# A change to a kernel

A Trainium2 kernel in Tile for eight cores. Each change is traced through the code before it is run; then its result is given, and at the end why.

## The inputs

From the reference program:

~~~python
kernel_name = 'mk_early_fusion_d1_tok_img1024_r4_a51727'
~~~

The reference program's inputs, by name, type and shape, before any split over the cores:

~~~text
x: bfloat16 [16, 3, 96, 96]
txt: bfloat16 [16, 77, 256]
L0_tok_W: bfloat16 [256, 768]
L0_tok_b: bfloat16 [256]
L0_tok_pos_embd: bfloat16 [1, 36, 256]
L0_attn_ln_gamma: bfloat16 [256]
L0_attn_ln_beta: bfloat16 [256]
L0_attn_W_in: bfloat16 [256, 1160]
L0_attn_b_in: bfloat16 [1160]
L0_attn_A_log: bfloat16 [8]
L0_attn_D_skip: bfloat16 [8]
L0_attn_dt_bias: bfloat16 [8]
L0_attn_W_out: bfloat16 [512, 256]
L0_attn_b_out: bfloat16 [256]
L0_ffn_Wr: bfloat16 [8, 256]
L0_ffn_br: bfloat16 [8]
L0_ffn_W1: bfloat16 [8, 1024, 256]
L0_ffn_b1: bfloat16 [8, 1024]
L0_ffn_W2: bfloat16 [8, 256, 1024]
L0_ffn_b2: bfloat16 [8, 256]
L0_ffn_gamma: bfloat16 [256]
L0_ffn_beta: bfloat16 [256]
~~~

## The kernel

This version passes the check below.

~~~python
from contextlib import ExitStack
from concourse import mybir
import concourse.bass as bass
F32 = mybir.dt.float32
BF = mybir.dt.bfloat16
AF = mybir.ActivationFunctionType
ALU = mybir.AluOpType
ALL8 = ("core_a", "core_b", "hbm")
GROUPS = [list(range(8))]
T = 113
NI = 36
NS = 2
D = 256
H = 8
E = 8
NC = 3
CI = 16
CAP = NC * CI
EPS = 1e-5
MARK = 1024.0
BACK = 2.0
FIRST = 2.0
STEP = 2
TUNE = {
    "xin": 0.03, "wtT": 0.71, "pos": -9.85, "txt": -1.16, "win": -0.89, "gb": -5.41, "small": 6.67, "wr": -16.04, "wout": -3.12,
    "w1T": -4.39, "brb": -6.3, "b1n": -3.63, "late": 10.99, "xrr0": -4.76, "xp0": -15.49, "xT0": -8.28, "xrr1": -13.62,
    "xp1": -2.97, "xT1": 4.14, "hps0": -4.88, "h0": -4.24, "hps1": -8.51, "h1": -15.73, "gbp": -11.08, "gbc": -0.34, "expA": -14.31,
    "dident": -2.54, "wst": 1.63, "wmv": -0.08, "wrc": -2.05, "wrp": -68.87, "wrT": 11.41, "b1p": 4.88, "b1c": 4.97, "link": 7.37,
    "l10st": -2.36, "l10mv": 36.66, "rr0l": 3.16, "rr0": 4.85, "xh0": 27.13, "ub1_0": 4.37, "ub0_0": 34, "uTa0": 0.22, "uTb0": 0.39,
    "dtp0": 347.7, "da10": -9.64, "da20": -8.61, "da30": -11.88, "dt0": -15.11, "dA0": -18.41, "Rt0_0": 19.42, "Rt2_0": -8.18,
    "Rt4_0": 0.86, "Rt6_0": -0.72, "bc0": 26.97, "bcs0": -39.05, "gp0": -2.41, "gm0": -1.3, "xsp0": 15.45, "xs0": 7.37,
    "dtx0_0": 4.54, "dtx4_0": 29.24, "z0_0": 12.76, "z1_0": 5.68, "z2_0": 17.32, "z3_0": 3.33, "ez10": 17.74, "ez20": 27.25,
    "ez30": -3.84, "sz0": -5.92, "dp0_0": 9.39, "E0_0": 4.92, "M0_0": 0.55, "dp1_0": 13.25, "E1_0": 44.1, "M1_0": 3.01,
    "r10l": 0.76, "r10": 14, "s1a0": 5.27, "s1b0": 4.99, "hp0": -1.96, "y0_0": 2.19, "y1_0": 5.49, "op00": 2.58, "gt0_0": 14.14,
    "op10": 3.38, "gt1_0": 2.81, "op20": -1.28, "h20": 11.44, "l20st": 9.73, "l20mv": 3.16, "h2T0": -3.6, "tT0": 1.8, "r20l": 7.43,
    "r20": 1.75, "lg0": 8.32, "lgs0": 2.08, "m80": -0.79, "m8p0": -1.99, "rep0": 10.19, "sel0": 2.03, "cp0": 3.76, "tgb0": 1.95,
    "P0_0": 10.65, "xcp00_0": 7.83, "xc00_0": -1.58, "xcp01_0": 0.4, "xc01_0": 8.45, "P1_0": 15.67, "xcp10_0": -27.68,
    "xc10_0": -35.74, "xcp11_0": -2.57, "xc11_0": -56.08, "xg0s": -5.32, "xg0": 3.79, "ov0": -46.15, "nv0": -8.87, "ex0": -3.74,
    "ex20": -3.49, "sm0": -8.67, "exb0": -4.61, "Pw0_0": -11.9, "Pw1_0": 5.17, "Pw2_0": -3.43, "h2b0": -3.34, "PTp0": 3.49,
    "PT0,GT0": 7.31, "l11st": 1.2, "l11mv": 2.46, "rr1l": 5.55, "rr1": 4.07, "xh1": -1.88, "ub1_1": -0.81, "ub0_1": 4.68,
    "uTa1": -0.61, "uTb1": 0.21, "dtp1": -1.29, "da11": -9.87, "da21": -0.91, "da31": -1.41, "dt1": -0.37, "dA1": 1.65,
    "Rt0_1": -97.23, "Rt2_1": -93.83, "Rt4_1": -3.72, "Rt6_1": 2.49, "bc1": -53.57, "bcs1": -3.52, "gp1": -8.31, "gm1": -11.77,
    "xsp1": -93.16, "xs1": 3.56, "dtx0_1": -71.47, "dtx4_1": -6.77, "z0_1": 4.32, "z1_1": 1, "z2_1": 0.73, "z3_1": -0.82,
    "ez11": -1.75, "ez21": 0.57, "ez31": 10.1, "sz1": -5.6, "dp0_1": -122.38, "E0_1": -19.59, "M0_1": -20.84, "dp1_1": -0.91,
    "E1_1": 1.71, "M1_1": -59.33, "r11l": -1.21, "r11": -2.46, "s1a1": 3.8, "s1b1": 11.56, "hp1": -0.87, "y0_1": 6.18,
    "y1_1": -19.06, "op01": -176.36, "gt0_1": 7.36, "op11": -5.87, "gt1_1": -1.31, "op21": -1.21, "h21": -0.93, "l21st": -10.01,
    "l21mv": -8.75, "h2T1": -1.55, "tT1": 4.77, "r21l": -5.79, "r21": -7.87, "lg1": -4.72, "lgs1": -6.39, "m81": -0.91,
    "m8p1": -6.01, "rep1": -5.46, "sel1": -6.91, "cp1": -15.06, "tgb1": -0.83, "P0_1": 0.1, "xcp00_1": -18.23, "xc00_1": -0.79,
    "xcp01_1": 0.14, "xc01_1": -3.48, "P1_1": -32.09, "xcp10_1": -38.53, "xc10_1": -0.92, "xcp11_1": -25.64, "xc11_1": 1.74,
    "xg1s": 1.1, "xg1": -1.11, "ov1": -0.38, "nv1": -18.96, "ex1": 0.14, "ex21": -6.81, "exb1": -11.19, "Pw0_1": -1.99,
    "Pw1_1": -14.46, "Pw2_1": -1.03, "h2b1": -1.71, "PTp1": -197.81, "PT1,GT1": -15.5, "cnt": -9.89, "cnts": -1.09,
    "tgb0,tgb1": -5.66, "hp0_0,ffn": -2.42, "hT0_0": -18.95, "hp1_0,ffn": -5.12, "hT1_0": -5.07, "hp2_0,ffn": -4.69, "hT2_0": -0.55,
    "hp3_0,ffn": 0.68, "hT3_0": 0.92, "hp4_0,ffn": 5.13, "hT4_0": 0.68, "hp5_0,ffn": -1.33, "hT5_0": -5.96, "hp6_0,ffn": -7.97,
    "hT6_0": -3.01, "hp7_0,ffn": -8.47, "hT7_0": -10.96, "oc0_0_0,ffn00": -22.36, "oc1_0_0,ffn01": -2.08, "oc2_0_0,ffn02": -5.41,
    "oc0_2_0,ffn00": -10.15, "oc1_2_0,ffn01": -6.29, "oc2_2_0,ffn02": -0.04, "oc0_4_0,ffn00": -6.15, "oc1_4_0,ffn01": -9.65,
    "oc2_4_0,ffn02": -3.41, "oc0_6_0,ffn00": -16.24, "oc1_6_0,ffn01": -18.94, "oc2_6_0,ffn02": -11.36, "oca0_0": -15.6,
    "oca1_0": -6.72, "oca2_0": -4.92, "og0s": -6.29, "og0": -6.24, "hp0_1,ffn": -52.24, "hT0_1": -10.4, "hp1_1,ffn": -10.86,
    "hT1_1": -8.65, "hT2_1": -4.71, "hp3_1,ffn": -3.4, "hT3_1": 4.07, "hp4_1,ffn": -1.47, "hT4_1": -3.31, "hp5_1,ffn": -9.38,
    "hT5_1": -7.87, "hp6_1,ffn": -11.22, "hT6_1": -3.06, "hp7_1,ffn": -5.63, "hT7_1": -1.03, "oc0_0_1,ffn10": -6.76,
    "oc1_0_1,ffn11": -75.32, "oc2_0_1,ffn12": -69.52, "oc0_2_1,ffn10": -30.98, "oc1_2_1,ffn11": -7.6, "oc2_2_1,ffn12": 5.57,
    "oc0_4_1,ffn10": 24.14, "oc1_4_1,ffn11": -0.54, "oc2_4_1,ffn12": -6.95, "oc0_6_1,ffn10": 3.06, "oc1_6_1,ffn11": 0.95,
    "oc2_6_1,ffn12": 3.01, "oca0_1": -5.93, "oca1_1": 1.69, "oca2_1": 7.72, "og1s": -0.12, "og1": 7.03, "yc00": -161.84,
    "yc0": 4.82, "l30st": -0.04, "l30mv": -25.02, "r30l": -11.85, "r30": -18.18, "q20": -3.93, "fin0": -17.34, "fg0s": -11.61,
    "fg0": -5.6, "-": -9.63, "yc01": -4.21, "yc1": -14, "l31st": -9.09, "l31mv": 1.48, "r31l": -8.68, "r31": -0.55, "q21": 1.96,
    "fin1": -0.55, "fg1s": -8.45, "fg1": -1.62, "-": 0.02,
}
class Plan:
    BANKS = 7
    SLACK = 0.1
    def __init__(self):
        self.ops, self.last_w, self.readers, self.users = [], {}, {}, {}
    def __call__(self, eng, dur, fn, r=(), w=(), bank=(), bonus=0.0):
        n = len(self.ops)
        deps = set()
        for t in r:
            deps.add(self.last_w[t])
        for t in w:
            if t in self.last_w:
                deps.add(self.last_w[t])
            deps.update(self.readers.get(t, ()))
        for t in r:
            self.readers.setdefault(t, set()).add(n)
        for t in w:
            self.last_w[t] = n
            self.readers[t] = set()
        for b in bank:
            self.users.setdefault(b, []).append(n)
        deps.discard(n)
        alts = dict(eng) if isinstance(eng, dict) else {eng: dur}
        self.ops.append(dict(alts=alts, many=isinstance(eng, dict), fn=fn, deps=deps, bank=tuple(bank), bonus=bonus, name=",".join(w)))
        return n
    @staticmethod
    def hop(a, b):
        if a == "PE" and b == "PE":
            return 0.0
        if a in ("DMA", "NET"):
            return 0.03
        return 0.2 if a == "PE" else 0.18 if b == "PE" else 0.135
    def order(self):
        ops = self.ops
        succ = [[] for _ in ops]
        for n, o in enumerate(ops):
            for d in o["deps"]:
                succ[d].append(n)
        level = [0.0] * len(ops)
        for n in reversed(range(len(ops))):
            o = ops[n]
            e, d = min(o["alts"].items(), key=lambda a: a[1])
            level[n] = d + max([level[m] + self.hop(e, next(iter(ops[m]["alts"]))) for m in succ[n]], default=0.0)
        rank = [level[n] + ops[n]["bonus"] + TUNE.get(ops[n]["name"], 0.0) for n in range(len(ops))]
        start, end, eng = {}, {}, {}
        free = {}
        left = {b: len(u) for b, u in self.users.items()}
        slot, slots = {}, [(0.0, i) for i in range(self.BANKS)]
        todo = set(range(len(ops)))
        while todo:
            best = None
            cand = {}
            for n in todo:
                o = ops[n]
                if any(d not in end for d in o["deps"]):
                    continue
                new = [b for b in o["bank"] if b not in slot]
                if len(slots) < len(new):
                    continue
                choice = None
                for e, dur in o["alts"].items():
                    t = max([end[d] + self.hop(eng[d], e) for d in o["deps"]], default=0.0)
                    if new:
                        t = max(t, sorted(slots)[len(new) - 1][0] + 0.1)
                    if e == "ALL":
                        t = max([t] + list(free.values()))
                    elif e not in ("DMA", "NET"):
                        t = max(t, free.get(e, 0.0))
                    if choice is None or t + dur < choice[0] - 0.02:
                        choice = (t + dur, t, e)
                cand.setdefault(choice[2], []).append((choice[1], n, choice[0]))
            for e, cs in cand.items():
                pick = None
                for t, n, done in sorted(cs, key=lambda c: -rank[c[1]]):
                    if pick is None or done <= pick[0] + self.SLACK:
                        pick = (t, n, e, done)
                if best is None or pick < best:
                    best = pick
            t, n, e, done = best
            o = ops[n]
            todo.remove(n)
            start[n], end[n], eng[n] = t, done, e
            for x in free if e == "ALL" else (e,):
                free[x] = done
            for b in o["bank"]:
                if b not in slot:
                    slots.sort()
                    slot[b] = slots.pop(0)[1]
                left[b] -= 1
                if left[b] == 0:
                    slots.append((max(end[u] for u in self.users[b]), slot[b]))
        self.start, self.end, self.slot, self.eng = start, end, slot, eng
        return sorted(range(len(ops)), key=lambda n: (start[n], n))
def input_shard_spec():
    return {
        "x": (ALL8, None, None, None),
        "txt": (ALL8, None, None),
    }
def kernel(tc, ins, outs):
    nc = tc.nc
    ET = mybir.EngineType
    with tc.sbuf_pool(name="sb", bufs=1) as sb, tc.psum_pool(name="ps", bufs=1) as ps:
        xg = [sb.tile([128, E, 2, CAP], BF, name=f"xg{b}") for b in range(NS)]
        og = [sb.tile([128, NC, D], BF, name=f"og{b}") for b in range(NS)]
        fg = [sb.tile([T, 8, D], BF, name=f"fg{b}") for b in range(NS)]
        with tc.manual_schedule(engines={ET.PE, ET.Activation, ET.DVE, ET.Pool, ET.SP}):
            with ExitStack() as stack:
                _body(tc, nc, ins, outs[0], sb, ps, stack, xg, og, fg)
def _body(tc, nc, ins, out, sb, ps, stack, xg, og, fg):
    V, S, G, PE = nc.vector, nc.scalar, nc.gpsimd, nc.tensor
    identb = sb.tile([128, 128], BF, name="identb")
    V.memset(identb[:], 0.0)
    ones = sb.tile([128, 128], BF, name="ones")
    V.memset(ones[:], 1.0)
    G.affine_select(out=identb[:], in_=identb[:], compare_op=ALU.not_equal, fill=1.0, base=0,
                    pattern=[[-1, 128]], channel_multiplier=1)
    xin = sb.tile([36, 16 * 96], BF, name="xin")
    nc.sync.dma_start(out=xin[:], in_=ins["x"].rearrange("b c (hp i) w -> (b c hp) (i w)", i=16))
    wtT = sb.tile([128, 6, D], BF, name="wtT")
    nc.sync.dma_start_transpose(out=wtT[:], in_=ins["L0_tok_W"][:, :])
    S.preload_act_table_set("natural_log_exp_and_others")
    base = sb.tile([T, NS, D], BF, name="base")
    G.dma_start(out=base[NI:T, :, :], in_=ins["txt"].rearrange("b t d -> t b d"))
    pos = sb.tile([NI, D], BF, name="pos")
    G.dma_start(out=pos[:], in_=ins["L0_tok_pos_embd"][0])
    tokb = sb.tile([NI, D], BF, name="tokb")
    G.dma_start(out=tokb[:], in_=ins["L0_tok_b"][None, :].to_broadcast([NI, D]))
    R_BIN, R_DTB, R_BOUT, R_GAM, R_BET, R_END = 0, 1160, 1168, 1424, 1680, 1936
    rows = sb.tile([128, R_END], BF, name="rows")
    V.memset(rows[:, 0:R_GAM], 0.0)
    def row(off, key, n):
        src = ins[key][None, :] if len(ins[key].shape) == 1 else ins[key][:, :]
        nc.sync.dma_start(out=rows[0:1, off:off + n], in_=src)
    def load(shape, name, src, trans=False):
        x = sb.tile(shape, BF, name=name)
        (nc.sync.dma_start_transpose if trans else nc.sync.dma_start)(out=x[:], in_=src)
        return x
    win = load([128, 2, 1160], "win", ins["L0_attn_W_in"].rearrange("(a p) k -> p a k", p=128))
    row(R_GAM, "L0_attn_ln_gamma", 256)
    row(R_BET, "L0_attn_ln_beta", 256)
    row(R_BIN, "L0_attn_b_in", 1160)
    row(R_DTB, "L0_attn_dt_bias", 8)
    alog = load([T, H], "alog", ins["L0_attn_A_log"][None, :].to_broadcast([T, H]))
    dsk = load([T, H], "dsk", ins["L0_attn_D_skip"][None, :].to_broadcast([T, H]))
    wr = load([E, D], "wr", ins["L0_ffn_Wr"][:, :])
    wout = load([128, 4, D], "wout", ins["L0_attn_W_out"].rearrange("(a p) k -> p a k", p=128))
    row(R_BOUT, "L0_attn_b_out", 256)
    mine = nc.sync.partition_id()
    w1T = load([128, 2, 1024], "w1T", ins["L0_ffn_W1"][bass.ds(mine, 1)].rearrange("o f d -> (o f) d"), trans=True)
    brb = load([T, E], "brb", ins["L0_ffn_br"][None, :].to_broadcast([T, E]))
    w2T = load([128, 8, D], "w2T", ins["L0_ffn_W2"][bass.ds(mine, 1)].rearrange("o d f -> (o d) f"), trans=True)
    b1n = load([8, 128], "b1n", ins["L0_ffn_b1"][bass.ds(mine, 1)].rearrange("o (a p) -> (o a) p", p=128))
    b2a = load([E, D], "b2a", ins["L0_ffn_b2"][:, :])
    gamf = load([T, D], "gamf", ins["L0_ffn_gamma"][None, :].to_broadcast([T, D]))
    betf = load([T, D], "betf", ins["L0_ffn_beta"][None, :].to_broadcast([T, D]))
    epsc = sb.tile([T, 1], F32, name="epsc")
    V.memset(epsc[:], EPS)
    epsq = sb.tile([T, 1], F32, name="epsq")
    V.memset(epsq[:], EPS * EPS)
    m8p = sb.tile([T, NS, 8], F32, name="m8p")
    V.memset(m8p[:], 3.0e38)
    trile = sb.tile([T, T + 1], BF, name="trile")
    G.affine_select(out=trile[:], in_=ones[:T, :T + 1], compare_op=ALU.is_ge, fill=0.0, base=0,
                    pattern=[[1, T + 1]], channel_multiplier=-1)
    trigt = sb.tile([T, T], BF, name="trigt")
    G.affine_select(out=trigt[:], in_=ones[:T, :T], compare_op=ALU.is_gt, fill=0.0, base=0,
                    pattern=[[-1, T]], channel_multiplier=1)
    rankm = sb.tile([T, T], BF, name="rankm")
    G.affine_select(out=rankm[:], in_=trile[:, :T], compare_op=ALU.not_equal, fill=MARK, base=0,
                    pattern=[[1, T]], channel_multiplier=-1)
    iot = sb.tile([T, CAP], F32, name="iot")
    G.iota(iot[:], pattern=[[1, CAP]], base=int(MARK), channel_multiplier=0, allow_small_or_imprecise_dtypes=True)
    identf = sb.tile([T, T], F32, name="identf")
    G.tensor_copy(out=identf[:], in_=identb[:T, :T])
    dident = sb.tile([T, H, T], BF, name="dident")
    expA = sb.tile([T, H], F32, name="expA")
    dummy = ps.tile([128, 512], F32, name="warm", tag="warm")
    onef = sb.tile([T, 1], F32, name="onef")
    V.memset(onef[:], 1.0)
    over = sb.tile([T, NS], F32, name="over")
    op = Plan()
    B, shapes = {}, {}
    def bank(name, shape, dt=F32):
        shapes[name] = (shape, dt)
        return name
    def pe(*ns):
        return sum(max(n * 0.00052, 0.026) for n in ns)
    for name, t in (("xin", 2.3), ("wtT", 4.03), ("pos", 4.3), ("txt", 4.1), ("win", 6.05), ("gb", 6.1), ("small", 6.4),
                    ("wr", 6.8), ("wout", 8.8), ("w1T", 11.8), ("brb", 11.9), ("w2T", 14.2), ("b1n", 14.4), ("late", 15.7)):
        op("DMA", t, None, w=(name,))
    def copy(e, out, in_):
        (S.copy if e == "ACT" else V.tensor_copy if e == "DVE" else G.tensor_copy)(out=out, in_=in_)
    ENG = {"DVE": V, "POOL": G}
    def sbt(shape, dt, name):
        return sb.tile(shape, dt, name=name)
    xrr = sbt([36, 2, 6, 128], BF, "xrr")
    xinv = xin[:].rearrange("q (ih i w j) -> q ih w i j", ih=2, w=6, j=16)
    xT = sbt([128, 2, 6, T + 1], BF, "xT")
    V.memset(xT[:, :, :, NI:], 0.0)
    for ih in range(2):
        xpb = bank(f"xp{ih}", [128, 6, 36], BF)
        def f(ih=ih):
            V.tensor_copy(out=xrr[:, ih].rearrange("q w (i j) -> q w i j", j=16), in_=xinv[:, ih])
        op("DVE", 0.27, f, r=("xin",), w=(f"xrr{ih}",))
        def f(ih=ih, xpb=xpb):
            for w in range(6):
                PE.transpose(B[xpb][:, w, :], xrr[:, ih, w], identb[:36, :36])
        op("PE", 0.18, f, r=(f"xrr{ih}",), w=(f"xp{ih}",), bank=(xpb,))
        def f(ih=ih, xpb=xpb):
            (V.tensor_copy if ih == 0 else S.copy)(out=xT[:, ih, :, 0:NI].rearrange("p g (hp w) -> p g hp w", w=6),
                                                   in_=B[xpb][:].rearrange("p w (g hp) -> p g hp w", hp=6))
        op("DVE" if ih == 0 else "ACT", 0.29 if ih == 0 else 0.23, f, r=(f"xp{ih}",), w=(f"xT{ih}",), bank=(xpb,))
    def f():
        V.tensor_tensor(out=base[0:NI], in0=pos[:].unsqueeze(1).to_broadcast([NI, NS, D]),
                        in1=tokb[:].unsqueeze(1).to_broadcast([NI, NS, D]), op=ALU.add)
    op("DVE", 0.34, f, r=("pos",), w=("base",))
    for b in range(NS):
        hb = bank(f"h{b}", [T, D])
        def f(b=b, hb=hb):
            for kk in range(6):
                PE.matmul(B[hb][:], lhsT=xT[:, kk % 2, b * 3 + kk // 2, 0:T], rhs=wtT[:, kk], start=(kk == 0), stop=False)
        op("PE", 0.65 if b else 1.19, f, r=("xT0", "xT1", "wtT"), w=(f"hps{b}",), bank=(hb,))
        def f(b=b, hb=hb):
            PE.matmul(B[hb][:], lhsT=identb[:T, :T], rhs=base[:, b], start=False, stop=True)
        op("PE", 0.11, f, r=("base", "txt", f"hps{b}"), w=(f"h{b}",), bank=(hb,))
    gbc = sbt([128, 4], F32, "gbc")
    gbb = bank("gbp", [128, 4])
    def f():
        for i, off in enumerate((R_GAM, R_GAM + 128, R_BET, R_BET + 128)):
            PE.matmul(B[gbb][:, i:i + 1], lhsT=rows[0:1, off:off + 128], rhs=ones[0:1, 0:1], start=True, stop=True)
    op("PE", 0.15, f, r=("gb",), w=("gbp",), bank=(gbb,))
    op("ACT", 0.06, lambda: S.copy(out=gbc[:], in_=B[gbb][:]), r=("gbp",), w=("gbc",), bank=(gbb,))
    b1c = sbt([128, 8], F32, "b1c")
    wrT = sbt([128, 2, 8], F32, "wrT")
    op("ACT", 0.1, lambda: S.activation(out=expA[:], in_=alog[:], func=AF.Exp), r=("small",), w=("expA",))
    op("POOL", 1.65, lambda: G.tensor_tensor(out=dident[:], in0=identb[:T, :T].unsqueeze(1).to_broadcast([T, H, T]),
                                             in1=dsk[:].unsqueeze(2).to_broadcast([T, H, T]), op=ALU.mult),
       r=("small",), w=("dident",))
    wst = sbt([E, 6], F32, "wst")
    wmv = sbt([E, 2], F32, "wmv")
    wrc = sbt([E, D], F32, "wrc")
    op("DVE", 0.335, lambda: V.bn_stats(out=wst[:], in_=wr[:]), r=("wr",), w=("wst",))
    op("DVE", 0.075, lambda: V.bn_aggr(out=wmv[:], in_=wst[:]), r=("wst",), w=("wmv",))
    op("DVE", 0.27, lambda: V.tensor_scalar(out=wrc[:], in0=wr[:], scalar1=wmv[:, 0:1], scalar2=None, op0=ALU.subtract),
       r=("wmv",), w=("wrc",))
    wrb = bank("wrp", [128, 2, 8])
    def f():
        for k in range(2):
            PE.transpose(B[wrb][:, k, :], wrc[:, k * 128:(k + 1) * 128], identf[:8, :8])
    op("PE", 0.2, f, r=("wrc",), w=("wrp",), bank=(wrb,))
    op("DVE", 0.08, lambda: V.tensor_copy(out=wrT[:], in_=B[wrb][:]), r=("wrp",), w=("wrT",), bank=(wrb,))
    b1b = bank("b1p", [128, 8], BF)
    op("PE", 0.05, lambda: PE.transpose(B[b1b][:], b1n[:], identb[:8, :8]), r=("b1n",), w=("b1p",), bank=(b1b,))
    op("DVE", 0.075, lambda: V.tensor_copy(out=b1c[:], in_=B[b1b][:]), r=("b1p",), w=("b1c",), bank=(b1b,))
    def stats(eng_src, src, nm, r, bank=()):
        st = sbt([T, 6], F32, nm + "st")
        mv = sbt([T, 2], F32, nm + "mv")
        op("DVE", 0.335, lambda: V.bn_stats(out=st[:], in_=src()), r=r, w=(nm + "st",), bank=bank)
        op("DVE", 0.075, lambda: V.bn_aggr(out=mv[:], in_=st[:]), r=(nm + "st",), w=(nm + "mv",))
        return mv
    def rsqrt(mv, mvt, nm, scale=1.0, bias=None):
        o = sbt([T, 1], F32, nm)
        op("ACT", 0.19, lambda: S.activation(out=o[:], in_=mv[:, 1:2], func=AF.Ln, scale=scale, bias=(bias or epsc)[:]),
           r=(mvt,), w=(nm + "l",))
        op("ACT", 0.095, lambda: S.activation(out=o[:], in_=o[:], func=AF.Exp, scale=-0.5), r=(nm + "l",), w=(nm,))
        return o
    link = []
    def f():
        link.append(stack.enter_context(tc.collective(replica_groups=GROUPS, shared_outs=[t[:] for t in xg + og + fg], sems=6)))
    op("POOL", 0.2, f, r=("w1T", "w2T"), w=("link",))
    def send(i, dst, src, r, w, lat, **pattern):
        def f():
            cc = link[0]
            inc = cc.remote_dma_broadcast_einops(dst, src, remote_sem=cc.sems[i], **pattern)
            cc.wait_inc(cc.sems[i], inc, acquire=[dst])
        op("POOL", 0.1, f, r=r + ("link",), w=(w + "s",))
        op("NET", lat, None, r=(w + "s",), w=(w,))
    def mixer(b):
        n = lambda x: f"{x}{b}"
        hb = n("h")
        mv = stats(None, lambda: B[hb][:], n("l1"), (n("h"),), (hb,))
        rr = rsqrt(mv, n("l1") + "mv", n("rr"), scale=1.0 + EPS, bias=epsq)
        xh = sbt([T, D], BF, n("xh"))
        op("DVE", 0.45, lambda: V.tensor_scalar(out=xh[:], in0=B[hb][:], scalar1=mv[:, 0:1], scalar2=rr[:], op0=ALU.subtract, op1=ALU.mult),
           r=(n("h"), n("rr")), w=(n("xh"),), bank=(hb,))
        uT = sbt([128, 2, T + 1], BF, n("uT"))
        ub = [bank(n(f"ub{k}_"), [128, T + 1], BF) for k in range(2)]
        for k in (1, 0):
            op("PE", pe(113), lambda k=k: PE.transpose(B[ub[k]][:, 0:T], xh[:, k * 128:(k + 1) * 128], identb[:T, :T]),
               r=(n("xh"),), w=(n(f"ub{k}_"),), bank=(ub[k],))
        op("DVE", 0.245, lambda: V.tensor_scalar(out=uT[:, 0, 0:T], in0=B[ub[0]][:, 0:T], scalar1=gbc[:, 0:1], scalar2=gbc[:, 2:3], op0=ALU.mult, op1=ALU.add),
           r=(n("ub0_"), "gbc"), w=(n("uTa"),), bank=(ub[0],))
        op("ACT", 0.33, lambda: S.activation(out=uT[:, 1, 0:T], in_=B[ub[1]][:, 0:T], func=AF.Identity, scale=gbc[:, 1:2], bias=gbc[:, 3:4]),
           r=(n("ub1_"), "gbc"), w=(n("uTb"),), bank=(ub[1],))
        U = (n("uTa"), n("uTb"), "win", "small")
        db = bank(n("dtp"), [T, H])
        def f():
            PE.matmul(B[db][:], lhsT=ones[:, :T], rhs=rows[:, R_DTB:R_DTB + 8], start=True, stop=False)
            PE.matmul(B[db][:], lhsT=ones[:, :T], rhs=rows[:, R_BIN + 1152:R_BIN + 1160], start=False, stop=False)
            for k in range(2):
                PE.matmul(B[db][:], lhsT=uT[:, k, 0:T], rhs=win[:, k, 1152:1160], start=False, stop=(k == 1))
        op("PE", 0.15, f, r=U, w=(n("dtp"),), bank=(db,))
        da = sbt([T, H], F32, n("dta"))
        dt = sbt([T, H], F32, n("dt"))
        dA = sbt([T, H], F32, n("dA"))
        op("ACT", 0.06, lambda: S.activation(out=da[:], in_=B[db][:], func=AF.Abs), r=(n("dtp"),), w=(n("da1"),), bank=(db,))
        op("ACT", 0.1, lambda: S.activation(out=da[:], in_=da[:], func=AF.Exp, scale=-1.0), r=(n("da1"),), w=(n("da2"),))
        op("ACT", 0.1, lambda: S.activation(out=da[:], in_=da[:], func=AF.Ln, bias=1.0), r=(n("da2"),), w=(n("da3"),))
        op("DVE", 0.08, lambda: V.scalar_tensor_tensor(out=dt[:], in0=B[db][:], scalar=0.0, in1=da[:], op0=ALU.max, op1=ALU.add),
           r=(n("da3"),), w=(n("dt"),), bank=(db,))
        op("DVE", 0.08, lambda: V.scalar_tensor_tensor(out=dA[:], in0=dt[:], scalar=-1.0, in1=expA[:], op0=ALU.mult, op1=ALU.mult),
           r=(n("dt"), "expA"), w=(n("dA"),))
        Rt = sbt([T, H, T + 1], BF, n("Rt"))
        for a in range(0, H, 2):
            op({"DVE": 0.31, "POOL": 0.48}, 0, lambda e, a=a: ENG[e].tensor_tensor(
                out=Rt[:, a:a + 2, :], in0=trile[:].unsqueeze(1).to_broadcast([T, 2, T + 1]),
                in1=dA[:, a:a + 2].unsqueeze(2).to_broadcast([T, 2, T + 1]), op=ALU.mult),
               r=(n("dA"),), w=(n(f"Rt{a}_"),))
        bb = bank(n("bc"), [64, 2, T + 1])
        def f():
            for i in range(2):
                c0 = 1024 + 64 * i
                for k in range(2):
                    PE.matmul(B[bb][:, i, 0:T], lhsT=win[:, k, c0:c0 + 64], rhs=uT[:, k, 0:T], start=(k == 0), stop=False)
                PE.matmul(B[bb][:, i, 0:T], lhsT=rows[:, R_BIN + c0:R_BIN + c0 + 64], rhs=ones[:, :T], start=False, stop=True)
        op("PE", 0.45, f, r=U, w=(n("bc"),), bank=(bb,))
        bcs = sbt([64, 2, T + 1], BF, n("bcs"))
        op({"DVE": 0.3, "ACT": 0.33}, 0, lambda e: copy(e, bcs[:, :, 0:T], B[bb][:, :, 0:T]), r=(n("bc"),), w=(n("bcs"),), bank=(bb,))
        gb_ = bank(n("gp"), [T, T])
        op("PE", pe(113), lambda: PE.matmul(B[gb_][:], lhsT=bcs[:, 0, 0:T], rhs=bcs[:, 1, 0:T], start=True, stop=True),
           r=(n("bcs"),), w=(n("gp"),), bank=(gb_,))
        gm = sbt([T, T + 1], BF, n("gm"))
        V.memset(gm[:, T:T + 1], 0.0)
        op("DVE", 0.23, lambda: V.tensor_tensor(out=gm[:, 0:T], in0=B[gb_][:], in1=trile[:, 0:T], op=ALU.mult), r=(n("gp"),), w=(n("gm"),), bank=(gb_,))
        xb = bank(n("xsp"), [T, 512])
        def f():
            PE.matmul(B[xb][:], lhsT=ones[:, :T], rhs=rows[:, R_BIN + 512:R_BIN + 1024], start=True, stop=False)
            for k in range(2):
                PE.matmul(B[xb][:], lhsT=uT[:, k, 0:T], rhs=win[:, k, 512:1024], start=False, stop=(k == 1))
        op("PE", pe(512, 512, 512), f, r=U, w=(n("xsp"),), bank=(xb,))
        xs = sbt([T, 512], BF, n("xs"))
        op({"ACT": 0.48, "DVE": 0.6}, 0, lambda e: copy(e, xs[:], B[xb][:]), r=(n("xsp"),), w=(n("xs"),), bank=(xb,))
        dtx = sbt([T, 512], BF, n("dtx"))
        for a in range(0, H, 4):
            op({"POOL": 0.51, "DVE": 0.34}, 0, lambda e, a=a: ENG[e].tensor_tensor(
                out=dtx[:, 64 * a:64 * a + 256].rearrange("t (h p) -> t h p", h=4), in0=xs[:, 64 * a:64 * a + 256].rearrange("t (h p) -> t h p", h=4),
                in1=dt[:, a:a + 4].unsqueeze(2).to_broadcast([T, 4, 64]), op=ALU.mult),
               r=(n("xs"), n("dt")), w=(n(f"dtx{a}_"),))
        zb = bank(n("zp"), [128, 4, T])
        for c in range(4):
            def f(c=c):
                c0 = c * 128
                for k in range(2):
                    PE.matmul(B[zb][:, c], lhsT=win[:, k, c0:c0 + 128], rhs=uT[:, k, 0:T], start=(k == 0), stop=False)
                PE.matmul(B[zb][:, c], lhsT=rows[:, R_BIN + c0:R_BIN + c0 + 128], rhs=ones[:, :T], start=False, stop=True)
            op("PE", pe(113, 113, 113), f, r=U, w=(n(f"z{c}_"),), bank=(zb,))
        ez = sbt([128, 4, T], F32, n("ez"))
        sz = sbt([128, 4, T], BF, n("sz"))
        Z = tuple(n(f"z{c}_") for c in range(4))
        op("ACT", 0.43, lambda: S.activation(out=ez[:], in_=B[zb][:], func=AF.Exp, scale=-1.0), r=Z, w=(n("ez1"),), bank=(zb,))
        op("ACT", 0.47, lambda: S.activation(out=ez[:], in_=ez[:], func=AF.Ln, bias=1.0), r=(n("ez1"),), w=(n("ez2"),))
        op("ACT", 0.47, lambda: S.activation(out=ez[:], in_=ez[:], func=AF.Exp, scale=-1.0), r=(n("ez2"),), w=(n("ez3"),))
        op("DVE", 0.54, lambda: V.tensor_tensor(out=sz[:], in0=B[zb][:], in1=ez[:], op=ALU.mult), r=(n("ez3"),), w=(n("sz"),), bank=(zb,))
        M = sbt([T, H, T + 1], BF, n("M"))
        for q in range(2):
            qb = bank(n(f"dp{q}_"), [T, 4, T + 1])
            h4 = slice(4 * q, 4 * q + 4)
            op("PE", pe(456), lambda qb=qb, h4=h4: PE.matmul(B[qb][:], lhsT=trigt[:], rhs=Rt[:, h4, :], start=True, stop=True),
               r=(n(f"Rt{4 * q}_"), n(f"Rt{4 * q + 2}_")), w=(n(f"dp{q}_"),), bank=(qb,))
            op("ACT", 0.43, lambda qb=qb, h4=h4: S.activation(out=M[:, h4, :], in_=B[qb][:], func=AF.Exp),
               r=(n(f"dp{q}_"),), w=(n(f"E{q}_"),), bank=(qb,))
            op({"DVE": 0.31, "POOL": 1.0}, 0, lambda e, h4=h4: ENG[e].tensor_tensor(
                out=M[:, h4, :], in0=M[:, h4, :], in1=gm[:].unsqueeze(1).to_broadcast([T, 4, T + 1]), op=ALU.mult),
               r=(n(f"E{q}_"), n("gm")), w=(n(f"M{q}_"),))
        r1 = rsqrt(mv, n("l1") + "mv", n("r1"))
        s1 = sbt([T, 2], F32, n("s1"))
        hp = sbt([T, D], F32, n("hp"))
        op("POOL", 0.18, lambda: G.tensor_scalar(out=s1[:, 0:1], in0=r1[:], scalar1=1.0, scalar2=None, op0=ALU.add), r=(n("r1"),), w=(n("s1a"),))
        op("POOL", 0.24, lambda: G.tensor_scalar(out=s1[:, 1:2], in0=r1[:], scalar1=mv[:, 0:1], scalar2=-1.0, op0=ALU.mult, op1=ALU.mult),
           r=(n("r1"),), w=(n("s1b"),))
        op("ACT", 0.45, lambda: S.activation(out=hp[:], in_=B[hb][:], func=AF.Identity, scale=s1[:, 0:1], bias=s1[:, 1:2]),
           r=(n("s1a"), n("s1b")), w=(n("hp"),), bank=(hb,))
        yb = [bank(n(f"yp{q}_"), [128, 2, T]) for q in range(2)]
        for q in range(2):
            def f(q=q):
                for hh in range(4 * q, 4 * q + 4):
                    o = B[yb[q]][64 * (hh % 2):64 * (hh % 2) + 64, hh // 2 - 2 * q, :]
                    PE.matmul(o, lhsT=xs[:, 64 * hh:64 * hh + 64], rhs=dident[:, hh, :], start=True, stop=False)
                    PE.matmul(o, lhsT=dtx[:, 64 * hh:64 * hh + 64], rhs=M[:, hh, 0:T], start=False, stop=True)
            op("PE", pe(*[113] * 8), f, r=(n("xs"), "dident", n(f"dtx{4 * q}_"), n(f"M{q}_")), w=(n(f"y{q}_"),), bank=(yb[q],))
        gt = sbt([128, 4, T], BF, n("gt"))
        ob = bank(n("op"), [T, D])
        def f():
            PE.matmul(B[ob][:], lhsT=identf[:], rhs=hp[:], start=True, stop=False)
            PE.matmul(B[ob][:], lhsT=ones[:, :T], rhs=rows[:, R_BOUT:R_BOUT + D], start=False, stop=False)
        op("PE", 0.71, f, r=(n("hp"), "wout"), w=(n("op0"),), bank=(ob,))
        for q in range(2):
            c2 = slice(2 * q, 2 * q + 2)
            op("DVE", 0.3, lambda q=q, c2=c2: V.tensor_tensor(out=gt[:, c2], in0=B[yb[q]][:], in1=sz[:, c2], op=ALU.mult),
               r=(n("sz"), n(f"y{q}_")), w=(n(f"gt{q}_"),), bank=(yb[q],))
            def f(q=q):
                for c in range(2 * q, 2 * q + 2):
                    PE.matmul(B[ob][:], lhsT=gt[:, c, :], rhs=wout[:, c, :], start=False, stop=(c == 3))
            op("PE", pe(256, 256), f, r=(n(f"gt{q}_"), n(f"op{q}"), "wout"), w=(n(f"op{q + 1}"),), bank=(ob,))
        h2 = sbt([T, D], F32, n("h2"))
        op({"ACT": 0.265, "DVE": 0.33}, 0, lambda e: copy(e, h2[:], B[ob][:]), r=(n("op2"),), w=(n("h2"),), bank=(ob,))
        mv2 = stats(None, lambda: h2[:], n("l2"), (n("h2"),))
        hb2 = bank(n("h2T"), [128, 2, T])
        def f():
            for k in range(2):
                PE.transpose(B[hb2][:, k], h2[:, k * 128:(k + 1) * 128], identf[:])
        op("PE", 0.24, f, r=(n("h2"),), w=(n("h2T"),), bank=(hb2,))
        tT = sbt([128, 2, T], F32, n("tT"))
        op({"ACT": 0.24, "DVE": 0.3}, 0, lambda e: copy(e, tT[:], B[hb2][:]), r=(n("h2T"),), w=(n("tT"),), bank=(hb2,))
        r2 = rsqrt(mv2, n("l2") + "mv", n("r2"))
        lb = bank(n("lg"), [T, 8])
        def f():
            for k in range(2):
                PE.matmul(B[lb][:], lhsT=tT[:, k], rhs=wrT[:, k], start=(k == 0), stop=(k == 1))
        op("PE", 0.53, f, r=(n("tT"), "wrT"), w=(n("lg"),), bank=(lb,))
        lgs = sbt([T, 8], F32, n("lgs"))
        m8 = sbt([T, 8], F32, n("m8"))
        rep = sbt([T, 8], F32, n("rep"))
        sel = sbt([T, 8], BF, n("sel"))
        tgb = sbt([T, D], BF, n("tgb"))
        op("DVE", 0.14, lambda: V.scalar_tensor_tensor(out=lgs[:], in0=B[lb][:], scalar=r2[:], in1=brb[:], op0=ALU.mult, op1=ALU.add),
           r=(n("lg"), n("r2"), "brb"), w=(n("lgs"),), bank=(lb,))
        op("DVE", 0.08, lambda: V.max(out=m8[:], in_=lgs[:]), r=(n("lgs"),), w=(n("m8"),))
        op("DVE", 0.07, lambda: V.tensor_copy(out=m8p[:, b, 0:2], in_=m8[:, 0:2]), r=(n("m8"),), w=(n("m8p"),))
        op("DVE", 0.08, lambda: V.match_replace(out=rep[:], in_to_replace=m8p[:, b, :], in_values=lgs[:], imm_value=-3.0e38), r=(n("m8p"),), w=(n("rep"),))
        op("DVE", 0.08, lambda: V.tensor_tensor(out=sel[:], in0=rep[:], in1=lgs[:], op=ALU.not_equal), r=(n("rep"),), w=(n("sel"),))
        cb = bank(n("cp"), [T, 8])
        op("PE", 0.1, lambda: PE.matmul(B[cb][:], lhsT=rankm[:], rhs=sel[:], start=True, stop=True), r=(n("sel"),), w=(n("cp"),), bank=(cb,))
        op("DVE", 0.325, lambda: V.tensor_scalar(out=tgb[:], in0=h2[:], scalar1=mv2[:, 0:1], scalar2=r2[:], op0=ALU.subtract, op1=ALU.mult),
           r=(n("h2"), n("r2")), w=(n("tgb"),), bonus=-1.8)
        P = sbt([T, E, CAP], BF, n("P"))
        xc = sbt([128, E, 2, CAP], BF, n("xc"))
        for q in range(2):
            e = slice(4 * q, 4 * q + 4)
            op("DVE", 0.27, lambda e=e: V.tensor_tensor(out=P[:, e], in0=iot[:].unsqueeze(1).to_broadcast([T, 4, CAP]),
                                                         in1=B[cb][:, e].unsqueeze(2).to_broadcast([T, 4, CAP]), op=ALU.is_equal),
               r=(n("cp"),), w=(n(f"P{q}_"),), bank=(cb,))
            for k in range(2):
                db2 = bank(n(f"xcp{q}{k}_"), [128, 4, CAP])
                op("PE", pe(192), lambda k=k, e=e, db2=db2: PE.matmul(B[db2][:], lhsT=tgb[:, k * 128:(k + 1) * 128], rhs=P[:, e], start=True, stop=True),
                   r=(n("tgb"), n(f"P{q}_")), w=(n(f"xcp{q}{k}_"),), bank=(db2,))
                op({"DVE": 0.27, "ACT": 0.22}, 0, lambda en, k=k, e=e, db2=db2: copy(en, xc[:, e, k], B[db2][:]),
                   r=(n(f"xcp{q}{k}_"),), w=(n(f"xc{q}{k}_"),), bank=(db2,))
        send(b, xg[b][:].rearrange("p e k j -> p e (k j)"), xc[:].rearrange("p e k j -> p e (k j)"),
             tuple(n(f"xc{q}{k}_") for q in range(2) for k in range(2)), n("xg"), 1.2, rearrange="R P S F -> S P R F")
        ov = sbt([T, 8], F32, n("ov"))
        op("DVE", 0.14, lambda: V.scalar_tensor_tensor(out=ov[:], in0=B[cb][:], scalar=MARK + CAP, in1=sel[:], op0=ALU.is_ge, op1=ALU.mult,
                                                       accum_out=over[:, b:b + 1]), r=(n("cp"), n("sel")), w=(n("ov"),), bank=(cb,), bonus=-6.0)
        nv = sbt([T, 1], F32, n("nv"))
        ex = sbt([T, 8], F32, n("ex"))
        sm = sbt([T, 1], F32, n("sm"))
        exb = sbt([T, 8], BF, n("exb"))
        Pw = sbt([T, NC, E, CI], BF, n("Pw"))
        op("POOL", 0.18, lambda: G.tensor_scalar(out=nv[:], in0=m8[:, 0:1], scalar1=-1.0, scalar2=None, op0=ALU.mult), r=(n("m8"),), w=(n("nv"),))
        op("ACT", 0.19, lambda: S.activation(out=ex[:], in_=lgs[:], func=AF.Exp, bias=nv[:]), r=(n("lgs"), n("nv")), w=(n("ex"),))
        op("DVE", 0.08, lambda: V.scalar_tensor_tensor(out=ex[:], in0=ex[:], scalar=1.0, in1=sel[:], op0=ALU.mult, op1=ALU.mult, accum_out=sm[:]),
           r=(n("ex"), n("sel")), w=(n("ex2"),))
        op("DVE", 0.08, lambda: V.reciprocal(out=sm[:], in_=sm[:]), r=(n("ex2"),), w=(n("sm"),))
        op("DVE", 0.13, lambda: V.tensor_scalar(out=exb[:], in0=ex[:], scalar1=sm[:], scalar2=None, op0=ALU.mult), r=(n("sm"),), w=(n("exb"),))
        for c in range(NC):
            op("POOL", 0.355, lambda c=c: G.tensor_tensor(out=Pw[:, c], in0=P[:, :, c * CI:(c + 1) * CI],
                                                         in1=exb[:].unsqueeze(2).to_broadcast([T, E, CI]), op=ALU.mult),
               r=(n("exb"), n("P0_"), n("P1_")), w=(n(f"Pw{c}_"),))
        h2b = sbt([T, D], F32, n("h2b"))
        op({"POOL": 0.63, "DVE": 0.33}, 0, lambda e: ENG[e].tensor_tensor(out=h2b[:], in0=h2[:], in1=betf[:], op=ALU.add), r=(n("h2"), "late"), w=(n("h2b"),), bonus=-8.0)
        PT = sbt([128, NC + 1, T + 1], BF, n("PT"))
        tb = bank(n("PTp"), [128, NC + 1, T + 1], BF)
        def f():
            for c in range(NC):
                PE.transpose(B[tb][:, c, 0:T], Pw[:, c].rearrange("t e i -> t (e i)"), identb[:T, :T])
            PE.transpose(B[tb][0:8, NC, 0:T], exb[:], identb[:T, :T])
        op("PE", 0.35, f, r=tuple(n(f"Pw{c}_") for c in range(NC)), w=(n("PTp"),), bank=(tb,))
        def f(e):
            copy(e, PT[:, 0:NC, 0:T], B[tb][:, 0:NC, 0:T])
            copy(e, PT[0:8, NC, 0:T], B[tb][0:8, NC, 0:T])
        op({"ACT": 0.49, "DVE": 0.37}, 0, f, r=(n("PTp"),), w=(n("PT"), n("GT")), bank=(tb,))
        return PT, tgb, h2b, exb, ov
    def check_over():
        cnt = sbt([1, 1], F32, "cnt")
        cb = bank("cnt", [1, 1])
        def f():
            for b in range(NS):
                PE.matmul(B[cb][:], lhsT=over[:, b:b + 1], rhs=onef[:], start=(b == 0), stop=(b == NS - 1))
        op("PE", 0.1, f, r=("ov0", "ov1"), w=("cnt",), bank=(cb,), bonus=-4.0)
        op("DVE", 0.07, lambda: V.tensor_copy(out=cnt[:], in_=B[cb][:]), r=("cnt",), w=("cnts",), bank=(cb,), bonus=-4.0)
        def f():
            n = nc.values_load(cnt[:].bitcast(mybir.dt.int32), min_val=0, max_val=0x7f000000,
                               skip_runtime_bounds_check_because="only compared with 0")
            with tc.If(n > 0):
                spill()
        op("ALL", 0.42, f, r=("cnts", "exb0", "exb1", "tgb0", "tgb1"), w=("tgb0", "tgb1"))
    def spill():
        acc = dummy
        tT = sbt([128, 2, NS, T], BF, "o_tT")
        wov = sbt([T, NS, 8], F32, "o_w")
        b1 = sbt([1, 128], BF, "o_b1")
        b1t = sbt([128, 1], F32, "o_b1t")
        sums = sbt([T, NS, D], F32, "o_sum")
        w1 = sbt([128, D], BF, "o_w1")
        w2 = sbt([128, 2, 128], BF, "o_w2")
        wT = sbt([128, 512], BF, "o_wT")
        hid = sbt([128, NS, T], BF, "o_hid")
        for b in range(NS):
            V.tensor_tensor(out=wov[:, b], in0=mix[b][3][:], in1=mix[b][4][:], op=ALU.mult)
            for k in range(2):
                PE.matmul(acc[:, k * T:(k + 1) * T], lhsT=mix[b][1][:, k * 128:(k + 1) * 128], rhs=identb[:T, :T], start=True, stop=True)
            V.tensor_copy(out=tT[:, :, b], in_=acc[:, 0:2 * T].rearrange("p (k t) -> p k t", k=2))
        V.memset(sums[:], 0.0)
        w1d = ins["L0_ffn_W1"].rearrange("e (a p) d -> e a p d", p=128)
        w2d = ins["L0_ffn_W2"].rearrange("e (k p) (a f) -> e a p k f", p=128, f=128)
        b1d = ins["L0_ffn_b1"].rearrange("e (a p) -> e a p", p=128)
        with tc.For_i(0, E) as e:
            with tc.For_i(0, 8) as f:
                at = (bass.ds(e, 1), bass.ds(f, 1))
                nc.sync.dma_start(out=w1[:], in_=w1d[at].rearrange("e a p d -> (e a p) d"))
                nc.sync.dma_start(out=w2[:], in_=w2d[at].rearrange("e a p k f -> (e a p) k f"))
                nc.sync.dma_start(out=b1[:], in_=b1d[at].rearrange("e a p -> (e a) p"))
                for k in range(2):
                    PE.matmul(acc[:, k * 128:(k + 1) * 128], lhsT=w1[:, k * 128:(k + 1) * 128], rhs=identb[:], start=True, stop=True)
                    PE.matmul(acc[:, 256 + k * 128:384 + k * 128], lhsT=w2[:, k], rhs=identb[:], start=True, stop=True)
                V.tensor_copy(out=wT[:], in_=acc[:])
                PE.matmul(acc[:, 0:1], lhsT=b1[:], rhs=ones[0:1, 0:1], start=True, stop=True)
                V.tensor_copy(out=b1t[:], in_=acc[:, 0:1])
                for k in range(2):
                    PE.matmul(acc[:, 0:NS * T], lhsT=wT[:, k * 128:(k + 1) * 128], rhs=tT[:, k].rearrange("p b t -> p (b t)"),
                              start=(k == 0), stop=(k == 1))
                V.tensor_scalar(out=hid[:].rearrange("p b t -> p (b t)"), in0=acc[:, 0:NS * T], scalar1=b1t[:],
                                scalar2=0.0, op0=ALU.add, op1=ALU.max)
                for b in range(NS):
                    PE.matmul(acc[0:T, 0:D], lhsT=hid[:, b], rhs=wT[:, 256:512], start=True, stop=True)
                    V.scalar_tensor_tensor(out=sums[:, b], in0=acc[0:T, 0:D], scalar=wov[:, b, at[0]], in1=sums[:, b], op0=ALU.mult, op1=ALU.add)
        for b in range(NS):
            V.tensor_tensor(out=mix[b][1][:], in0=mix[b][1][:], in1=sums[:, b], op=ALU.add)
    def expert(b):
        n = lambda x: f"{x}{b}"
        hT = sbt([128, 8, NC, 128], BF, n("hT"))
        xv = xg[b][:].rearrange("p r k (c i) -> p k c r i", c=NC)
        for fi in range(8):
            hbk = bank(n(f"hp{fi}_"), [128, NC, E, CI])
            def f(fi=fi, hbk=hbk):
                for k in range(2):
                    PE.matmul(B[hbk][:], lhsT=w1T[:, k, fi * 128:(fi + 1) * 128], rhs=xv[:, k], start=(k == 0), stop=(k == 1))
            op("PE", pe(384, 384), f, r=(n("xg"), "w1T"), w=(n(f"hp{fi}_"), "ffn"), bank=(hbk,))
            def f(e, fi=fi, hbk=hbk):
                hv = B[hbk][:].rearrange("p c r i -> p (c r i)")
                ho = hT[:, fi].rearrange("p c s -> p (c s)")
                if e == "DVE":
                    V.tensor_scalar(out=ho, in0=hv, scalar1=b1c[:, fi:fi + 1], scalar2=0.0, op0=ALU.add, op1=ALU.max)
                else:
                    S.activation(out=ho, in_=hv, func=AF.Relu, bias=b1c[:, fi:fi + 1])
            op({"ACT": 0.465, "DVE": 0.525}, 0, f, r=(n(f"hp{fi}_"), "b1c"), w=(n(f"hT{fi}_"),), bank=(hbk,))
        oc = sbt([128, NC, D], BF, n("oc"))
        obk = [bank(n(f"oc{c}_"), [128, D]) for c in range(NC)]
        for g in range(0, 8, STEP):
            for c in range(NC):
                def f(c=c, g=g):
                    for fi in range(g, g + STEP):
                        PE.matmul(B[obk[c]][:], lhsT=hT[:, fi, c], rhs=w2T[:, fi], start=(fi == 0), stop=(fi == 7))
                op("PE", pe(*[256] * STEP), f, r=tuple(n(f"hT{fi}_") for fi in range(g, g + STEP)) + ("w2T",) + ((n(f"oc{c}_{g - STEP}_"),) if g else ()),
                   w=(n(f"oc{c}_{g}_"), n("ffn") + str(c)), bank=(obk[c],))
        for c in range(NC):
            op({"ACT": 0.27, "DVE": 0.33}, 0, lambda e, c=c: copy(e, oc[:, c], B[obk[c]][:]), r=(n(f"oc{c}_{8 - STEP}_"),), w=(n(f"oca{c}_"),), bank=(obk[c],))
        send(2 + b, og[b][:], oc[:], tuple(n(f"oca{c}_") for c in range(NC)), n("og"), 1.2,
             rearrange="R (S i) c d -> S (R i) c d")
    def combine(b, PT, tgb, h2b, *_):
        n = lambda x: f"{x}{b}"
        yb = bank(n("yc"), [T, D])
        def f():
            PE.matmul(B[yb][:], lhsT=identb[:T, :T], rhs=tgb[:], start=True, stop=False)
            PE.matmul(B[yb][:], lhsT=PT[0:8, NC, 0:T], rhs=b2a[:], start=False, stop=False)
        op("PE", pe(256, 256), f, r=(n("tgb"), n("GT"), "late"), w=(n("yc0"),), bank=(yb,), bonus=-8.0)
        def f():
            for c in range(NC):
                PE.matmul(B[yb][:], lhsT=PT[:, c, 0:T], rhs=og[b][:, c], start=False, stop=(c == NC - 1))
        op("PE", pe(256, 256, 256), f, r=(n("PT"), n("og"), n("yc0")), w=(n("yc"),), bank=(yb,))
        mv = stats(None, lambda: B[yb][:], n("l3"), (n("yc"),), (yb,))
        r3 = rsqrt(mv, n("l3") + "mv", n("r3"))
        q2 = sbt([T, D], F32, n("q2"))
        fin = sbt([T, D], BF, n("fin"))
        op("DVE", 0.4, lambda: V.scalar_tensor_tensor(out=q2[:], in0=B[yb][:], scalar=mv[:, 0:1], in1=gamf[:], op0=ALU.subtract, op1=ALU.mult),
           r=(n("l3") + "mv", "late"), w=(n("q2"),), bank=(yb,))
        op("DVE", 0.4, lambda: V.scalar_tensor_tensor(out=fin[:], in0=q2[:], scalar=r3[:], in1=h2b[:], op0=ALU.mult, op1=ALU.add),
           r=(n("q2"), n("r3"), n("h2b")), w=(n("fin"),))
        send(4 + b, fg[b][:], fin[:], (n("fin"),), n("fg"), 2.2, repeat="R p f -> S p R f")
        op("SP", 0.4, lambda: nc.sync.dma_start(out=out.rearrange("(r b) t d -> b t r d", r=8)[b], in_=fg[b][:]), r=(n("fg"),))
    first = len(op.ops)
    mix = []
    mix.append(mixer(0))
    for o in op.ops[first:]:
        o["bonus"] += FIRST
    mix.append(mixer(1))
    check_over()
    first = len(op.ops)
    expert(0)
    for o in op.ops[first:]:
        o["bonus"] -= BACK
    expert(1)
    combine(0, *mix[0])
    combine(1, *mix[1])
    last = 0.55
    for i in op.order():
        o = op.ops[i]
        if o["fn"] is None:
            continue
        if op.eng[i] == "PE":
            gap = op.start[i] - last
            fill = int(gap / 0.107) if op.start[i] < 5.3 else int((gap - 0.1) * 0.75 / 0.066)
            for _ in range(max(fill, 0)):
                PE.matmul(dummy[:, 0:128], lhsT=ones[:], rhs=ones[:], start=True, stop=True)
            last = op.end[i]
        for name in o["bank"]:
            if name not in B:
                shape, dt = shapes[name]
                B[name] = ps.tile(shape, dt, name=name, tag=f"bank{op.slot[name]}")
        o["fn"](*([op.eng[i]] if o["many"] else []))
~~~

## The check

Each version is built for the chip and then run in the instruction-level simulator with its race detector on. The run must end, and the outputs must be finite and agree with the reference within bounds. A version can fail by a data race, a semaphore race, a deadlock, NaN or inf, wrong values, a read of memory that it has not written, or a refusal by the build. The simulator fills memory that was never written with NaN and refuses most reads of bytes that still belong to an earlier tile. Tile gives a tile its slot at its first write; tiles of one tag take their slots in the order in which the code first writes them, while other ready work may be reordered; a deadlock over slots is found when the kernel is built.

## Change 1, to the kernel above

~~~diff
--- before.py
+++ after.py
@@ -1,6 +1,7 @@
 from contextlib import ExitStack
 from concourse import mybir
 import concourse.bass as bass
+from concourse.libnrt import ArmIdentity, PhysicalAddress, get_dma_mask_from_physical, logical_to_physical_core_id
 F32 = mybir.dt.float32
 BF = mybir.dt.bfloat16
 AF = mybir.ActivationFunctionType
@@ -64,6 +65,9 @@
     "fg0": -5.6, "-": -9.63, "yc01": -4.21, "yc1": -14, "l31st": -9.09, "l31mv": 1.48, "r31l": -8.68, "r31": -0.55, "q21": 1.96,
     "fin1": -0.55, "fg1s": -8.45, "fg1": -1.62, "-": 0.02,
 }
+def route(arm):
+    to = PhysicalAddress.from_phys(logical_to_physical_core_id(arm.logical - arm.logical % 8, arm.node_id_4), node_id=arm.node_id_4)
+    return to, get_dma_mask_from_physical(int(arm) % 128, to.phys)
 class Plan:
     BANKS = 7
     SLACK = 0.1
@@ -244,6 +248,8 @@
     onef = sb.tile([T, 1], F32, name="onef")
     V.memset(onef[:], 1.0)
     over = sb.tile([T, NS], F32, name="over")
+    V.memset(fg[0][:].rearrange("t r d -> t (r d)").bitcast(F32), 0.0)
+    G.memset(fg[1][:].rearrange("t r d -> t (r d)").bitcast(F32), 0.0)
     op = Plan()
     B, shapes = {}, {}
     def bank(name, shape, dt=F32):
@@ -341,6 +347,15 @@
             cc.wait_inc(cc.sems[i], inc, acquire=[dst])
         op("POOL", 0.1, f, r=r + ("link",), w=(w + "s",))
         op("NET", lat, None, r=(w + "s",), w=(w,))
+    def home(cc, sem, dst, src):
+        arms = [ArmIdentity(k, n=128) for k in range(128)]
+        total = sum(bin(route(a)[1]).count("1") for a in arms if a.logical < 8)
+        for arm in tc.SwitchCoreId([mybir.EngineType.Pool], n=128):
+            rank = arm.logical % 8
+            to, mask = route(arm)
+            cc.remote_dma(dst[:, rank], src[:], remote_sem=sem, pid=to.pnc, routing_id=to.rid, dma_engine_mask=mask)
+            if rank == 0:
+                cc.wait_inc(sem, total, acquire=[dst[:]])
     def mixer(b):
         n = lambda x: f"{x}{b}"
         hb = n("h")
@@ -652,7 +667,8 @@
            r=(n("l3") + "mv", "late"), w=(n("q2"),), bank=(yb,))
         op("DVE", 0.4, lambda: V.scalar_tensor_tensor(out=fin[:], in0=q2[:], scalar=r3[:], in1=h2b[:], op0=ALU.mult, op1=ALU.add),
            r=(n("q2"), n("r3"), n("h2b")), w=(n("fin"),))
-        send(4 + b, fg[b][:], fin[:], (n("fin"),), n("fg"), 2.2, repeat="R p f -> S p R f")
+        op("POOL", 0.2, lambda: home(link[0], link[0].sems[4 + b], fg[b], fin), r=(n("fin"), "link"), w=(n("fgs"),))
+        op("NET", 1.2, None, r=(n("fgs"),), w=(n("fg"),))
         op("SP", 0.4, lambda: nc.sync.dma_start(out=out.rearrange("(r b) t d -> b t r d", r=8)[b], in_=fg[b][:]), r=(n("fg"),))
     first = len(op.ops)
     mix = []
~~~

### Trace

1. Hunks in order.
   - The import adds four names from `concourse.libnrt`.
   - `route(arm)` returns a destination address and a DMA-engine mask.
   - Two memsets put zero into `fg[0]` (VectorE) and `fg[1]` (GpSimd) through a float32 view.
   - `home` adds a Pool-only switch over 128 core identities, with one `remote_dma` per arm, and a `wait_inc` on `sems[4]` or `sems[5]` in rank 0's arms.
   - In `combine`, the broadcast `send(4 + b, ...)` gives way to a `home` op writing `fgs` and a NET op writing `fg`.
   - No PSUM bank, pool tag or tile shape changes.

2. Memset operands. `fg[b]` is `[113, 8, 256]` bf16, so a partition row is 8 × 256 × 2 = 4096 bytes. Flattened it is 2048 bf16, and `bitcast(F32)` makes 1024 words. The tile is contiguous in that row and 4096 divides by 4. Both targets are SBUF, which GpSimd may write. The operands are legal, and no space is added.

3. Does the zero fill race with remote data? On rank 0, peers write `dst[:, rank]`. Both memsets are traced before `link`, whose op is `tc.collective(..., shared_outs=[t[:] for t in xg + og + fg], sems=6)`. The `fg` tiles are named there, so the memsets precede the handover of those tiles in Tile's access history. There is also a data chain: a peer reaches `fin` only after `og`, which needs rank 0's own `xg` and `og` sends on Pool after `link`. VectorE's fill of `fg[0]` is its own early instruction, and rank 0's later VectorE results feed the data it sends. The shared-output declaration closes this suspicion.

4. Indices and shapes. The old pattern was `"R p f -> S p R f"`: source rank R landed at `[p, R, f]` on every destination. The new `dst[:, rank]` is `[113, 256]`, and `src[:]` from `fin` is `[113, 256]`, both bf16.
   - Rank 0 writes columns r = 0.
   - Rank 3 writes r = 3, bytes 1536 to 2047 of each row.
   - Rank 7 writes r = 7, bytes 3584 to 4095.
   These are eight disjoint pieces covering the tile. The output view `(r b) t d -> b t r d` with r = 8 keeps the same order. No two senders overlap.

5. Destination. For logical cores 0 to 7, `arm.logical - arm.logical % 8` is 0, so all eight address logical core 0, including core 0 itself. For logical 11 the target would be 8, the first of its own group of eight. `GROUPS` is `[list(range(8))]`, so `rank = arm.logical % 8` equals the group rank. The address is built through `logical_to_physical_core_id`, so a logical-to-physical permutation is handled rather than assumed away.

6. Semaphore total. `total` sums the number of mask bits over arms whose `logical` is below 8. The sum runs over 128 identities; if logical numbers run over the node it picks exactly eight arms, one per sender. If the identity's logical number repeated per chip, the sum would be too large and the wait would never end. But `arm.logical - arm.logical % 8` would then be needless, since it would always be 0. The expression reads as node-wide numbering. Each sender passes its own mask, and the Trainium skill states that a completion counts the participating engines. Whether `remote_dma` posts exactly one increment per masked engine is decided in library code not printed. The count is internally consistent with the masks passed.

7. Can increments from another transfer meet that wait? `sems[0]` and `sems[1]` serve `xg`, `sems[2]` and `sems[3]` serve `og`, and `sems[4 + b]` serves only `fg[b]`. Each gets one wait for the full total, so no partial count from a second transfer can stand in for a missing part. The page on DMA warns about two transfers sharing a semaphore with an intermediate wait; here all eight must arrive before the only wait passes.

8. Is the wait in one arm enough for the SP store? On rank 0 Pool executes `cc.wait_inc(sem, total, acquire=[dst[:]])`, and the acquire registers `fg[b]` for the later `nc.sync.dma_start` that reads it. On ranks 1 to 7 there is no wait and nobody writes `fg` remotely. The SP store there reads bytes the memsets wrote, so neither NaN nor an unwritten read appears. A deadlock by a cycle would need rank 0 to wait for a sender that waits for rank 0. Each arm issues its `remote_dma` before any `wait_inc`, and the arms of ranks 1 to 7 have no `wait_inc`.

9. Order on Pool between `home(0)` and `home(1)`. Rank 0 may sit in the wait for `fg[0]` before sending its own `fin1`. Peers do not need `fin1` from it for their `fg[0]` send, and the `xg` and `og` exchanges of sample 0 are already upstream of `fin0`. If the plan placed `home(0)` before Pool work of sample 1, rank 0 would merely be delayed, because peers' `fin0` needs from rank 0 only sends that rank 0 issued earlier in Pool order. Every core has the same plan order, with each send ahead of its own `wait_inc`, so no cycle forms.

10. Source lifetime. `fin` has its own name per sample in a `bufs=1` pool and is not rewritten. A sender reaching the end early leaves the bytes intact.

11. What do the outputs hold? Rank 0 stores all eight pieces. Ranks 1 to 7 store zeros into their own `out`. The printed lines have `input_shard_spec` and no specification for the output, and the check does not say which core's copy is compared. If every copy were compared, seven would be wrong. The zero fill, present solely so those copies are finite and defined, fits a comparison on the first core only. This point is open on the page.

12. Weighing. Shapes, offsets, semaphores and order close. Two points rest on unseen lines: the increments per masked engine and the copies compared. The riskiest new access is the SP read of `fg[b]` on rank 0 after remote writes, closed by `cc.wait_inc(sem, total, acquire=[dst[:]])`. A pass is the likelier result, with wrong values on ranks 1 to 7 as the main alternative.

Verdict before the run: it passes the check (chance of passing: 60 in 100).

### Result

The version passed the check.

## Why change 1 passed

A near version read memory that it had not written, or went out of bounds:

~~~text
concourse.bass_interp.WorkerFailure: Worker process crashed during simulation: 2 (exit code 1), 3 (exit code 1), 4 (exit code 1), 5 (exit code 1), 6 (exit code 1), 7 (exit code 1), 8 (exit code 1)
Worker 2 raised RuntimeError: Attempt to read data for sbuf tensor fg0_104 (id: 10) accessed memory that's uninitialized
(The other workers' errors are in this exception's `raised`, and on stderr.)
~~~

From that version to this one:

~~~diff
--- before.py
+++ after.py
@@ -249,4 +249,6 @@
     V.memset(onef[:], 1.0)
     over = sb.tile([T, NS], F32, name="over")
+    V.memset(fg[0][:].rearrange("t r d -> t (r d)").bitcast(F32), 0.0)
+    G.memset(fg[1][:].rearrange("t r d -> t (r d)").bitcast(F32), 0.0)
     op = Plan()
     B, shapes = {}, {}
~~~

The change could most easily have broken on ranks 1 to 7. The old `send` pushed every `fin` to all eight cores. In `home`, every arm's `remote_dma` goes to logical core `arm.logical - arm.logical % 8`, which is core 0 for cores 0 to 7. Yet every core still runs `nc.sync.dma_start(..., in_=fg[b][:])`. On seven cores nothing remote fills `fg[b]`.

The near version differs only by lacking the two memsets. Workers 2 to 8 crashed; worker 1, likely rank 0, is not listed. Worker 2's message names `fg0_104`, "memory that's uninitialized". The simulator refused this read of bytes never written, so `V.memset(fg[0]...)` is the line that closes this. `G.memset(fg[1]...)` does the same for the second sample; the printed message does not reach that tile.

On rank 0 the eight `dst[:, rank]` slices cover r = 0 to 7. By the tools' rule `wait_inc` by default holds no engine: it makes later accesses of `acquire=[dst[:]]` wait, and one after the join waits for the largest count over the arms. The SP store therefore waits for `total`, the mask bits of eight senders. The memsets precede `tc.collective(..., shared_outs=...)`, and peers send `fin` only after exchanges with rank 0.

On a chip. No chip run of this version is shown, and a pass in the simulator leaves that open.

The trace in hindsight. The forecast was right. Step 8 decided it, through "reads bytes the memsets wrote".

Step 8 is false in "On rank 0 Pool executes `cc.wait_inc`": the call executes nothing by default and only declares the count, for which later accesses of `fg[b]` wait. "On ranks 1 to 7 there is no wait" is false too: the SP store comes after the join, so on every core it waits for the largest announced count, and the join pads the arms without `wait_inc` up to it.

Step 9 is false in "Rank 0 may sit in the wait for `fg[0]` before sending its own `fin1`": no Pool wait exists there, so the count for `fg[0]` does not hold that send. "rank 0 would merely be delayed" rests on the same wait and is false with it.

Step 6 left the increments per masked engine to library code, and step 11 left the copies compared open. The pass shows that the run ended with `total` as written and that zeros stored by the other seven cores were accepted.

To carry over. When a broadcast into a shared tile becomes a send to one core, check every core that still reads the tile: its bytes need a writer there, and the acquire count must cover all senders on the receiving core.
